# A change to a kernel

A Trainium2 kernel in raw Bass. Each change is traced through the code before it is run; then its result is given, and at the end why.

## The inputs

From the reference program:

~~~python
kernel_name = 'mk_xattn_ffn_d1_seqx_r4_a3f61a'
~~~

The reference program's inputs, by name, type and shape:

~~~text
x: float32 [2, 1024, 256]
ctx_1024: float32 [2, 64, 256]
L0_xattn_Wq: float32 [256, 16, 64]
L0_xattn_Wk: float32 [256, 16, 64]
L0_xattn_Wv: float32 [256, 16, 64]
L0_xattn_Wth1: float32 [16, 16]
L0_xattn_Wth2: float32 [16, 16]
L0_xattn_Wo: float32 [16, 64, 256]
L0_ffn_centroids: float32 [8, 256]
L0_ffn_ln_g: float32 [256]
L0_ffn_ln_b: float32 [256]
L0_ffn_w1: float32 [8, 256, 1024]
L0_ffn_b1: float32 [8, 1024]
L0_ffn_w2: float32 [8, 1024, 256]
L0_ffn_b2: float32 [8, 256]
~~~

## The kernel

This version passes the check below. Parts that the changes do not touch are left out, as marked.

~~~python
import concourse.bass as bass
from concourse import mybir
from contextlib import ExitStack
P = 128
B, Q, C = 2, 1024, 256
K, H, D = 64, 16, 64
T = B * Q // P
CC = C // P
HD = H * D
K8 = 8
KG = K // K8
GROUPS = B * KG
COLS = H * K
E, F = 8, 1024
FC = F // P
CAP = B * Q // E
ST = CAP // P
ROUNDS, BITS = 8, 4
NT = 2 ** BITS
# ... lines 20 to 25 stand in the diff
LO = 16
EPS = 1e-5
WARM, BUSY = 12, 3
TAKEN = -3.0e38
# ... lines 30 to 36 stand in the diff
    rows_dram = nc.dram_tensor("rows_scratch", (B * Q, 2 * C), f32, kind="Internal").ap()
    with ExitStack() as top:
        def sb(name, shape, dt=f32, ctx=top):
            return ctx.enter_context(nc.sbuf_tensor(name, shape, dt))
        def sem(name):
            return top.enter_context(nc.semaphore(name))
        pair = [top.enter_context(nc.psum_tensor(f"pair{i}", [P, 1024], f32)) for i in range(4)]
        bank = [pair[i // 2][:, i % 2 * 512:(i % 2 + 1) * 512] for i in range(8)]
        cst = sb("cst", [P, C_END])
        ics = sb("ics", [P, ROUNDS + 1], i32)
# ... lines 47 to 49 left out
        ones_b = sb("ones_b", [P, 4 * P], bf16)
# ... lines 51 to 63 left out
        wneg = sb("wneg", [P, HD // P])
# ... lines 65 to 83 left out
        mv2 = sb("mv2", [P, 2, 2])
        sc = sb("sc", [P, 2, 8])
        S = sb("S", [P, E, T])
        M = sb("M", [P, NT, T])
        cmpb = sb("cmpb", [P, T2 * P], bf16)
        cntb = sb("cntb", [P, 1], bf16)
        ok = sb("ok", [P, NT])
        acc = sb("acc", [P, 2])
# ... lines 92 to 97 stand in the diff
        Htk = sb("Htk", [P, T, LO], f32r)
        Rt = sb("Rt", [LO, LO], f32r)
        Rx = sb("Rx", [P, LO])
# ... lines 101 to 115 left out
        w2s = sb("w2s", [P, 2, FC, C])
        with ExitStack() as tiles:
            pr = sb("pr", [P, 2, COLS], f32, tiles)
            pT = sb("pT", [P, 2, 2, COLS], f32r, tiles)
            x1 = sb("x1", [P, 2, C], f32, tiles)
# ... lines 121 to 127 stand in the diff
        s_wm, s_wcA, s_wcD = sem("wq_mean"), sem("wq_centred_act"), sem("wq_centred_dve")
        s_xTh, s_xTs = sem("xT_high"), sem("xT_rest")
        s_gc, s_gm, s_cent = sem("gain_centroids"), sem("their_means"), sem("centred_centroids")
        s_lg, s_mx, s_sub, s_exp = sem("logits_made"), sem("max_made"), sem("max_subtracted"), sem("exp_made")
        s_sum, s_rc, s_pn, s_pnD = sem("sum_made"), sem("recip_made"), sem("probs_made"), sem("last_probs_half_made")
        s_pT, s_pTh, s_pTs = sem("probs_transposed"), sem("probsT_high"), sem("probsT_rest")
        s_pv, s_x1, s_bn2, s_mv2 = sem("attn_made"), sem("x1_made"), sem("x1_stats"), sem("x1_mean_var")
        s_ln, s_yn, s_res = sem("ln_steps"), sem("yn_made"), sem("residual_made")
        s_row = [sem("row_stored_even"), sem("row_stored_odd")]
        s_yT, s_yTs, s_scp, s_sc = sem("yn_transposed"), sem("ynT_copied"), sem("scores_in_psum"), sem("scores_made")
        r_m, r_tr, r_cnt, r_tot = sem("masked_scores"), sem("scores_spread"), sem("counted"), sem("totals_made")
        r_j, r_int, r_neg, r_bits, r_cand = (sem("r_" + n) for n in ("sum", "sum_int", "neg", "bits", "cand"))
        r_ge, r_inc, r_rank, r_sel = sem("r_ge"), sem("r_inc"), sem("r_rank"), sem("r_sel")
        r_slt, r_slot, r_hl, r_pen1, r_pen, r_mpre = (sem("r_" + n) for n in ("slt", "slot", "hl", "pen1", "pen", "mpre"))
# ... lines 142 to 147 stand in the diff
        e_g = [sem(f"gathered{i}") for i in range(GB * ST)]
        e_gT, e_yT, e_yl, e_h, e_hs = sem("rows_transposed"), sem("rowsT_copied"), sem("rowsT_rest"), sem("hidden_in_psum"), sem("hidden_made")
        e_o, e_rb, e_fin = sem("expert_out"), sem("residual_bias"), sem("rows_final")
        e_out = [sem(f"rows_scattered{i}") for i in range(GB * ST)]
        block = top.enter_context(nc.Block())
        def wait(eng, s, val):
            if isinstance(val, int) and val <= 0:
                return
            eng.wait_ge(s, val)
        def wait_alone(eng, s, val):
            wait(eng, s, val)
            if not isinstance(val, int):
                eng.nop(nofuse=True)
        def steps(eng, first, loop_from, loop_to, last, step):
            for i in range(first, loop_from):
                step(i, i % 2)
            with eng.Fori(loop_from, loop_to - 1, 2) as i:
                step(i, loop_from % 2)
                step(i + 1, 1 - loop_from % 2)
            for i in range(loop_to, last):
# ... lines 168 to 173 stand in the diff
            return (u - lag) % 2
        A_FIRST, A_LOOP, A_LOOP_END, A_LAST = -1, 5, 15, T + 4
        DRAIN = T
        SLOTS = E + 3
        W1_PARTS = 4
        def is_last(t):
            return isinstance(t, int) and t == T - 1
        def probs_bank(t, g):
            return bank[g] if is_last(t) else bank[4 + g]
        def attn_bank(t):
# ... lines 184 to 189 stand in the diff
                                     ALU.mult)
        def search_bank(k):
            return bank[6 + k % 2]
        def state(k, col):
            return bank[7 - k % 2][:, col:col + 1].bitcast(i32)
# ... lines 195 to 206 left out
        def wait_copied(eng, f):
# ... lines 208 to 233 left out
        def _(sp):
            sp.dma_start(ctx_s[:], ctxT.rearrange("(c p) n -> p c n", p=P)).then_inc(s_in["ctx"], 16)
            sp.dma_start(wk_s[:], wk.rearrange("(c p) n -> p c n", p=P)).then_inc(s_in["wk"], 16)
            sp.dma_start(wv_s[:], wv.rearrange("(c p) n -> p c n", p=P)).then_inc(s_in["wv"], 16)
            for h in range(2):
                sp.dma_start(wqT_s[:, 4 * h:4 * h + 4, :],
                             wqT.rearrange("(j p) n -> p j n", p=P)[:, 4 * h:4 * h + 4, :]).then_inc(s_in[f"wq{h}"], 16)
            sp.dma_start(cst[:], consts).then_inc(s_in["cst"], 16)
            sp.dma_start(wo_s[:], wo.rearrange("(j p) n -> p j n", p=P)).then_inc(s_in["wo"], 16)
            sp.dma_start(xs[:], x.rearrange("(t p) c -> p t c", p=P)).then_inc(s_in["x"], 16)
            sp.dma_start(xTs[:], xT.rearrange("(c p) n -> p c n", p=P)).then_inc(s_in["xT"], 16)
            sp.dma_start(ics[:], iconsts).then_inc(s_in["small"], 16)
# ... lines 246 to 251 stand in the diff
            for e in range(2):
                sp.dma_start(w1s[:, e], w1[e].rearrange("(c p) f -> p c f", p=P)).then_inc(e_w1[e], 16)
                sp.dma_start(w2s[:, e], w2[e].rearrange("(c p) f -> p c f", p=P)).then_inc(e_w2[e], 16)
            def store_row(s, u):
                t = s - 4
                if live(t):
                    v = par(t, u, 4)
                    wait(sp, s_yn, t + 1)
# ... lines 260 to 269 stand in the diff
        def _(pool):
            for o, src in ((0, wth1), (1, wth2T)):
                for k in range(K8):
# ... lines 273 to 284 stand in the diff
                wait(pool, s_mv2, t + 1)
                wait(pool, s_yn, t - 1)
                wait(pool, s_sc, t - 1)
                wait_alone(pool, s_res, t - 1)
                n = 5 * t
                nc.gpsimd.tensor_scalar(col[0], var, 1.0, EPS, ALU.mult, ALU.add).then_inc(s_ln, 1)
                nc.gpsimd.tensor_scalar(col[1], var, 1.0 + EPS, EPS * EPS, ALU.mult, ALU.add).then_inc(s_ln, 1)
# ... lines 292 to 294 left out
                nc.gpsimd.tensor_scalar(sc[:, v, 4:6], sc[:, v, 2:4], m, -1.0, ALU.mult, ALU.mult).then_inc(s_ln, 1)
                nc.gpsimd.tensor_scalar(col[6], col[2], 1.0, 1.0, ALU.mult, ALU.add).then_inc(s_ln, 1)
            def attn(s, u):
# ... lines 298 to 308 left out
                if live(t):
                    v = par(t, u, 1)
                    wait(pool, s_exp, t + 1)
                    wait_alone(pool, s_rc, t + 1)
                    normalise(nc.gpsimd, v, 0, KG).then_inc(s_pn, 1)
# ... lines 314 to 325 stand in the diff
            def token_rows(e):
                pool.wait_ge(r_hoh, e + 1)
                if e > 0:
                    pool.wait_ge(r_R, e)
                nc.gpsimd.tensor_tensor(Htk[:], Hoh[:], tok.unsqueeze(2).to_broadcast([P, T, LO]), ALU.mult).then_inc(r_htk, 1)
            def gather(e):
                b = e % GB
                pool.wait_ge(r_idx, e + 1)
                for a in range(ST):
                    if e >= GB:
                        pool.wait_ge(e_out[ST * b + a], 16 * (e // GB))
                    pool.indirect_dma_start(
                        out=G[:, b, a, :], out_offset=None, in_=rows_dram,
                        in_offset=bass.IndirectOffsetOnAxis(ap=idx[:, e, a:a + 1], axis=0),
                    ).then_inc(e_g[ST * b + a], 16)
            def w1_rest(e, v, part):
                if part == 0:
                    pool.wait_ge(e_w1h, e + 1)
                c, half = part // 2, slice(part % 2 * F // 2, (part % 2 + 1) * F // 2)
                nc.gpsimd.tensor_tensor(w1p[:, 1, v, c, half], w1s[:, v, c, half], w1p[:, 0, v, c, half].bitcast(f32),
                                        ALU.subtract).then_inc(e_w1l, 1)
            def y_rest(e, v):
                for c in range(CC):
                    pool.wait_ge(e_yT, 4 * e + 2 * c + 2)
                    nc.gpsimd.tensor_tensor(yT[:, 1, v, c, :], yF[:, c, :], yT[:, 0, v, c, :].bitcast(f32),
                                            ALU.subtract).then_inc(e_yl, 1)
            def bias(e):
                b = e % GB
                for a in range(ST):
                    pool.wait_ge(e_g[ST * b + a], 16 * (e // GB + 1))
                    nc.gpsimd.tensor_tensor(G[:, b, a, C:], G[:, b, a, C:], b2s[:, e, :], ALU.add).then_inc(e_rb, 1)
            def scatter(e):
                b = e % GB
                for a in range(ST):
                    pool.wait_ge(e_fin, ST * e + a + 1)
                    pool.indirect_dma_start(
                        out=out, out_offset=bass.IndirectOffsetOnAxis(ap=idx[:, e, a:a + 1], axis=0),
# ... lines 363 to 381 stand in the diff
        def _(act):
            def mixed_high(f):
                act.wait_ge(s_fill, f + 1)
                nc.scalar.activation(mixed(f, 0), fill_bank(f)[:], ACT.Copy).then_inc(s_evA, 1)
            def x_high(t, v):
                nc.scalar.activation(xTp[:, 0, v, :].rearrange("p (c n) -> p c n", c=CC), xTs[:, :, ds(t * P, P)],
                                     ACT.Copy).then_inc(s_xTh, 1)
            def centre(h):
                act.wait_ge(s_wm, 2 * h + 2)
                for j in (4 * h + 2, 4 * h + 3):
                    nc.scalar.activation(wqT_s[:, j, :], wqT_s[:, j, :], ACT.Identity, bias=wneg[:, j:j + 1]).then_inc(s_wcA, 1)
            for f in range(LATE):
# ... lines 394 to 396 left out
                if f == 20:
                    act.wait_ge(s_in["cst"], 16)
# ... lines 399 to 414 left out
            def store_rows(t, v):
# ... lines 416 to 418 left out
                nc.scalar.activation(row[:, v, 0:C], x1[:, v, :], ACT.Identity, scale=sc[:, v, 3:4],
                                     bias=sc[:, v, 5:6]).then_inc(s_yn, 1)
                wait(act, s_ln, 5 * t + 5)
                nc.scalar.activation(row[:, v, C:], x1[:, v, :], ACT.Identity, scale=sc[:, v, 6:7],
                                     bias=sc[:, v, 4:5]).then_inc(s_res, 1)
# ... lines 424 to 471 left out
            def rows(e, v):
                act.wait_ge(e_gT, ST * (e + 1))
                if e > 0:
                    act.wait_ge(e_yl, CC * e)
                if e >= 2:
                    act.wait_ge(e_h, FC // 2 * (e - 1))
                for c in range(CC):
                    for to in (yF[:, c, :], yT[:, 0, v, c, :]):
                        nc.scalar.activation(to, bank[0][:, c * CAP:(c + 1) * CAP], ACT.Identity,
                                             scale=gbs[:, 0, c:c + 1], bias=gbs[:, 1, c:c + 1]).then_inc(e_yT, 1)
            def hidden(e, v, g):
                act.wait_ge(e_h, FC // 2 * e + g + 1)
                if e >= 2 and g == 0:
                    act.wait_ge(e_o, ST * (e - 1))
                for h in range(2):
                    f = 2 * g + h
                    nc.scalar.activation(hT[:, v, f, :], bank[1 + g % 2][:, h * CAP:(h + 1) * CAP], ACT.Gelu_apprx_tanh,
                                         bias=b1s[:, e * FC + f:e * FC + f + 1]).then_inc(e_hs, 1)
            act.wait_ge(s_in["small"], 64)
            act.wait_ge(s_sc, T)
            for v in range(2):
# ... lines 493 to 511 stand in the diff
            def mixed_rest(f):
                dve.wait_ge(s_evA, MIXED // 2 + f - MIXED + 1)
                nc.vector.tensor_tensor(mixed(f, 1), fill_bank(f)[:], mixed(f, 0).bitcast(f32), ALU.subtract).then_inc(s_evD, 1)
            def centre(h):
                q = slice(4 * h, 4 * h + 4)
                dve.wait_ge(s_in[f"wq{h}"], 16)
                nc.vector.tensor_reduce(wneg[:, q], wqT_s[:, q, :], AX.X, ALU.add).then_inc(s_wm, 1)
                dve.wait_ge(s_wm, 2 * h + 1)
                nc.vector.tensor_scalar(wneg[:, q], wneg[:, q], -1.0 / C, None, ALU.mult).then_inc(s_wm, 1)
                dve.wait_ge(s_wm, 2 * h + 2)
                for j in (4 * h, 4 * h + 1):
                    nc.vector.tensor_scalar(wqT_s[:, j, :], wqT_s[:, j, :], wneg[:, j:j + 1], None, ALU.add).then_inc(s_wcD, 1)
            def x_stats(t):
                dve.wait_ge(s_in["x"], 16)
                nc.vector.bn_stats(bst[:, t, :], xs[:, t, :]).then_inc(s_bn1, 1)
            def x_variance(h):
# ... lines 528 to 531 left out
                half = slice(h * T // 2, (h + 1) * T // 2)
# ... lines 533 to 649 left out
            normalise(nc.vector, x % 2, 0, KG // 2).then_inc(s_pnD, 1)
# ... lines 651 to 659 left out
            x1_stats(x, x % 2)
            x1_variance(x, x % 2)
# ... lines 662 to 679 stand in the diff
            def digit(k, r):
                return state(k, A_SHI + r) if r < DIRECT else acc[:, r % 2:r % 2 + 1].bitcast(i32)
            def before(k, r):
                return state(k, A_NEG) if r == 0 else state(k, A_BITS + (r - 1) % 2)
            def keep(k, r):
# ... lines 685 to 691 stand in the diff
                dve.wait_ge(r_j, n + 1)
                if r < DIRECT:
                    nc.vector.tensor_copy(state(k, A_SHI + r), acc[:, r:r + 1]).then_inc(r_int, 1)
# ... lines 695 to 705 stand in the diff
                b = e % GB
                dve.wait_ge(e_o, ST * e + a + 1)
                dve.wait_ge(e_rb, ST * e + a + 1)
                nc.vector.tensor_tensor(G[:, b, a, C:], bank[4 + a][:, 0:C], G[:, b, a, C:], ALU.add).then_inc(e_fin, 1)
# ... lines 710 to 716 stand in the diff
                    dve.wait_ge(r_pen, k)
                    dve.wait_ge(r_rank, k)
# ... lines 719 to 721 left out
                nc.vector.tensor_tensor_scan(INC[:], ones_v, GE[:], 0.0, ALU.mult, ALU.add).then_inc(r_inc, 1)
                if k > 0:
                    dve.wait_ge(r_pen, k)
                nc.vector.scalar_tensor_tensor(pen, GE[:, 0:T], TAKEN, pen, ALU.mult, ALU.add).then_inc(r_pen1, 1)
                dve.wait_ge(r_pen1, k + 1)
                if k + 1 < E:
                    nc.vector.tensor_tensor(Mpre, S[:, k + 1, :], pen, ALU.add).then_inc(r_mpre, 1)
                rank = search_bank(k)[:, A_RANK:A_RANK + 2 * T]
                dve.wait_ge(r_rank, k + 1)
                nc.vector.scalar_tensor_tensor(SEL[:], rank[:, T:], float(CAP), GE[:, T:], ALU.is_lt, ALU.mult).then_inc(r_sel, 1)
# ... lines 732 to 738 left out
            def slots(k):
                dve.wait_ge(r_slt, 2 * k + 2)
                nc.vector.scalar_tensor_tensor(slot, slt_v, -1.0, SLT[:], ALU.add, ALU.add).then_inc(r_slot, 1)
                nc.vector.scalar_tensor_tensor(pen, SEL[:], TAKEN, pen, ALU.mult, ALU.add).then_inc(r_pen, 1)
            def halves(k):
                dve.wait_ge(r_slot, k + 1)
                nc.vector.tensor_scalar(shl[1], slot, 4, None, ALU.arith_shift_right).then_inc(r_hl, 1)
                nc.vector.tensor_scalar(shl[0], slot, 15, None, ALU.bitwise_and).then_inc(r_hl, 1)
            def one_hot(k, half, to, s):
                if k > 0:
                    dve.wait_ge(r_R, k)
                dve.wait_ge(r_hl, 2 * k + 2)
                nc.vector.tensor_tensor(to[:], iota.unsqueeze(1).to_broadcast([P, T, LO]),
                                        shl[half].unsqueeze(2).to_broadcast([P, T, LO]), ALU.is_equal).then_inc(s, 1)
            def indices(k):
                dve.wait_ge(r_Rx, k + 1)
                nc.vector.tensor_tensor(Rx[:], bank[3][:, 32:32 + LO], smask, ALU.mult).then_inc(r_Rxm, 1)
                dve.wait_ge(r_Rxm, k + 1)
                with nc.allow_low_precision(reason="whole numbers below 2048"):
                    nc.vector.tensor_reduce(idx[:, k, :], Rx[:].rearrange("p (a b) -> p a b", a=ST), AX.X,
# ... lines 759 to 788 stand in the diff
        @block.tensor
        def _(pe):
            def mm(out_, l, r, start, stop):
                return nc.tensor.matmul(out_, l, r, start=start, stop=stop)
            def mm3(out_, l, r, start, stop):
                mm(out_, l(0), r(0), start, False)
                mm(out_, l(0), r(1), False, False)
                return mm(out_, l(1), r(0), False, stop)
# ... lines 797 to 799 left out
            pe.wait_ge(s_in["ctx"], 16)
            f = 0
            for w, name in ((wk_s, "wk"), (wv_s, "wv")):
                pe.wait_ge(s_in[name], 16)
# ... lines 804 to 857 left out
            def x1_transposed(t, v):
# ... lines 859 to 862 left out
                if not is_last(t):
                    wait(pe, s_sc, t)
# ... lines 865 to 867 left out
            def scores(t, v):
                wait(pe, s_yTs, t + 1)
                for c in range(CC):
                    last = mm(score_bank(t)[:, C:C + E], yTs[:, v, c * P:(c + 1) * P], gcent[:, c, :], c == 0, c == CC - 1)
                last.then_inc(s_scp, 1)
            def factor(t, i, g):
                return Bm[:, i, ds(t // (T // B) * KG + g, 1), :].rearrange("p g c -> p (g c)")
            def attn_high(t, v):
                for g in range(KG):
                    pe.wait_ge(s_pTh, 2 * t + g // 4 + 1)
                    for i in range(2):
                        mm(attn_bank(t)[:, 0:C], pT[:, 0, v, g * P:(g + 1) * P], factor(t, i, g), g == 0 and i == 0, False)
            def attn_rest(t, v):
                for g in range(KG):
                    pe.wait_ge(s_pTs, 2 * t + g // 4 + 1)
                    last = mm(attn_bank(t)[:, 0:C], pT[:, 1, v, g * P:(g + 1) * P], factor(t, 0, g), False, g == KG - 1)
                last.then_inc(s_pv, 1)
            def attn(s, u):
                t = s - 2
                if live(t):
# ... lines 888 to 891 left out
                    for g in range(2):
                        wait(pe, s_pTs, 2 * (t - 1) + g + 1)
# ... lines 894 to 914 left out
                if isinstance(s, int) and s == 2:
# ... lines 916 to 921 left out
                    for c in range(CC):
                        last = mm(bank[7][:, C + E:C + 2 * E], gbs[:, 1, c:c + 1].to_broadcast([P, P]), cent[:, c, :],
                                  c == 0, c == CC - 1)
                    last.then_inc(s_gm, 1)
                t = s - 2
                if live(t):
                    v = par(t, u, 2)
                    wait(pe, s_x1, t)
                    for g in range(KG):
                        wait(pe, s_pTs, 2 * t + g // 4 + 1)
                        last = mm3(bank[6][:, 0:C], lambda i: pT[:, i, v, g * P:(g + 1) * P],
                                   lambda i: factor(t, i, g), g == 0, g == KG - 1)
                    last.then_inc(s_pv, 1)
                t = s - 3
                if live(t):
                    scores(t, par(t, u, 3))
            steps(pe, A_FIRST, A_LOOP, A_LOOP_END, DRAIN, attn)
            x, y, z = T - 1, T - 2, T - 3
            pe.wait_ge(s_pn, y + 1)
            for g in range(2):
                pe.wait_ge(s_pTs, 2 * z + g + 1)
# ... lines 943 to 960 left out
            pe.wait_ge(s_sc, T)
            pe.wait_ge(r_init, 3)
            def spread_scores(k):
                pe.wait_ge(r_m, k + 1)
                for j in range(T2):
# ... lines 966 to 973 stand in the diff
                pe.wait_ge(r_ge, 2 * k + 2)
                mm(rank, tri_b[:], GE[:], True, False)
                pe.wait_ge(r_inc, k + 1)
                mm(rank, ones_b[:, 0:P], INC[:], False, True).then_inc(r_rank, 1)
            def tokens(k):
                pe.wait_ge(r_htk, k + 1)
                pe.wait_ge(r_loh, k + 1)
                for t in range(T):
                    last = mm(bank[3][0:LO, 0:LO], Loh[:, t, :], Htk[:, t, :], t == 0, t == T - 1)
                last.then_inc(r_R, 1)
            def spread(k):
                pe.wait_ge(r_Rt, k + 1)
                mm(bank[3][:, 32:32 + LO], exp_r[:], Rt[:], True, True).then_inc(r_Rx, 1)
            def rows(e, a):
                b = e % GB
                if e > 0 and a == 0:
                    pe.wait_ge(e_yT, 4 * e)
                pe.wait_ge(e_g[ST * b + a], 16 * (e // GB + 1))
                for c in range(CC):
                    last = nc.tensor.transpose(bank[0][:, c * CAP + a * P:c * CAP + (a + 1) * P],
                                               G[:, b, a, c * P:(c + 1) * P], ident)
                last.then_inc(e_gT, 1)
# ... lines 996 to 998 left out
            def up(e, f):
                v, g, q = e % 2, f // 2, f % 2
                if f == 0:
                    pe.wait_ge(e_w1l, W1_PARTS * (e + 1))
                if q == 0:
                    if g >= 2:
                        pe.wait_ge(e_hs, FC * e + 2 * (g - 1))
                    elif e > 0:
                        pe.wait_ge(e_hs, FC * (e - 1) + 2 * (g + 3))
                for c in range(CC):
                    if f == 0:
                        pe.wait_ge(e_yl, CC * e + c + 1)
                    last = mm3(bank[1 + g % 2][:, q * CAP:(q + 1) * CAP], lambda i: w1p[:, i, v, c, f * P:(f + 1) * P],
                               lambda i: yT[:, i, v, c, :], c == 0, c == CC - 1)
                if q == 1:
                    last.then_inc(e_h, 1)
            def down(e, n):
                v, a, f = e % 2, n // FC, n % FC
                if n == 0:
                    pe.wait_ge(e_w2[v], 16 * (e // 2 + 1))
                if f == 0 and e > 0:
                    pe.wait_ge(e_fin, ST * (e - 1) + a + 1)
                if a == 0:
                    pe.wait_ge(e_hs, FC * e + f + 1)
# ... lines 1023 to 1057 stand in the diff
                    ranks(k)
# ... lines 1059 to 1065 stand in the diff
    from concourse import mybir as mb
    from concourse.bass_utils import run_bass_kernel_spmd as run
    a = {k: np.asarray(v) for k, v in inputs.items()}
    g, b = a["L0_ffn_ln_g"], a["L0_ffn_ln_b"]
    consts = np.zeros((P, C_END), np.float32)
    p = np.arange(P)
# ... lines 1072 to 1084 left out
    consts[:, C_W + NT // 2] *= -7.0
    consts[:LO, C_EX:C_EX + P] = np.arange(LO)[:, None] == p % LO
    ic = np.zeros((P, ROUNDS + 1), np.int64)
    for r in range(ROUNDS):
        ic[:, r] = np.maximum(p // NS, r == 0) << (32 - BITS * (r + 1))
    ic[:, 0] = np.where(ic[:, 0] >= 2 ** 31, ic[:, 0] ^ 2 ** 31, ic[:, 0] ^ (2 ** 32 - 1))
# ... lines 1091 to 1096 stand in the diff
        "ctxT": a["ctx_1024"].reshape(B * K, C).T,
        "wqT": a["L0_xattn_Wq"].transpose(1, 2, 0).reshape(HD, C),
        "wk": a["L0_xattn_Wk"].reshape(C, HD),
        "wv": a["L0_xattn_Wv"].reshape(C, HD),
        "wo": a["L0_xattn_Wo"].reshape(HD, C),
        "wth1": a["L0_xattn_Wth1"],
        "wth2T": a["L0_xattn_Wth2"].T,
        "centT": a["L0_ffn_centroids"].T,
        "gb": np.stack([g.reshape(CC, P).T, b.reshape(CC, P).T], 1).reshape(P, 2 * CC),
        "w1": a["L0_ffn_w1"],
        "b1": a["L0_ffn_b1"].reshape(E * FC, P).T,
        "w2": a["L0_ffn_w2"],
# ... lines 1109 to 1114 stand in the diff
    args = [nc.dram_tensor(n + "_dram", arrays[n + "_dram"].shape, mb.dt.from_np(arrays[n + "_dram"].dtype),
                           kind="ExternalInput").ap() for n in _NAMES]
    out = nc.dram_tensor("out_dram", (B * Q, C), mb.dt.float32, kind="ExternalOutput").ap()
    build(nc, *args, out)
    r = run(nc, [arrays], core_ids=[0])
    return r.results[0]["out_dram"].reshape(B, Q, C)
~~~

## The check

Each version is built for the chip and then run in the instruction-level simulator with its race detector on. The run must end, and the outputs must be finite and agree with the reference within bounds. A version can fail by a data race, a semaphore race, a deadlock, NaN or inf, wrong values, a read of memory that it has not written, or a refusal by the build. The simulator fills memory that was never written with NaN and refuses most reads of bytes that still belong to an earlier tile.

## Change 1, to the kernel above

~~~diff
--- before.py
+++ after.py
@@ -20,6 +20,7 @@
 NS = P // NT
 T2 = T // NS
 DIRECT = 2
+FIRST = 2 ** (DIRECT * BITS)
 GB = 4
 BASE = 2.0 ** 23
 BASE_BITS = 0x4B000000
@@ -30,7 +31,7 @@
 C_ID, C_TRI, C_I8, C_IOTA, C_TOK, C_SM, C_EX, C_W, C_OH, C_END = 0, 128, 256, 264, 280, 296, 312, 440, 568, 584
 V_ONE, V_PEN, V_MPRE, V_SLT, V_SLOT, V_SHL = 64, 96, 112, 128, 144, 160
 A_TOT, A_RANK, A_CAND, A_BITS, A_NEG, A_SHI = 256, 288, 336, 338, 340, 342
-def build(nc, x, xT, ctxT, wqT, wk, wv, wo, wth1, wth2T, centT, gb, w1, b1, w2, b2, consts, iconsts, out):
+def build(nc, x, xT, ctxT, wqT, wk, wv, wo, wth1, wth2T, centT, gb, w1, b1, w2, b2, consts, iconsts, digits, out):
     f32, f32r, bf16, i32 = mybir.dt.float32, mybir.dt.float32r, mybir.dt.bfloat16, mybir.dt.int32
     ALU, ACT, AX = mybir.AluOpType, mybir.ActivationFunctionType, mybir.AxisListType
     ds = bass.ds
@@ -92,6 +93,10 @@
         GE = sb("GE", [P, 2 * T], bf16)
         INC = sb("INC", [P, 2 * T], bf16)
         SEL = sb("SEL", [P, T])
+        dig = sb("dig", [P, 2, FIRST])
+        hist = sb("hist", [P, FIRST], bf16)
+        atleast = sb("atleast", [P, FIRST], bf16)
+        ok1 = sb("ok1", [P, FIRST])
         SLT = sb("SLT", [P, T])
         Loh = sb("Loh", [P, T, LO], f32r)
         Hoh = sb("Hoh", [P, T, LO])
@@ -121,7 +126,7 @@
             row = sb("row", [P, 2, 2 * C], f32, tiles)
             yTs = sb("yTs", [P, 2, C], f32, tiles)
         w1p = sb("w1p", [P, 2, 2, CC, F], f32r)
-        s_in = {n: sem("in_" + n) for n in ("cst", "ctx", "wk", "wv", "wq0", "wq1", "wo", "rep", "small", "x", "xT", "b2")}
+        s_in = {n: sem("in_" + n) for n in ("cst", "ctx", "wk", "wv", "wq0", "wq1", "wo", "rep", "small", "x", "xT", "b2", "dig")}
         s_consts, s_ones, s_mix = sem("consts_made"), sem("ones_made"), sem("mix_made")
         s_fill, s_evA, s_evD = sem("bank_filled"), sem("filled_copied_act"), sem("filled_copied_dve")
         s_bn1, s_mv1, s_ve1, s_r1 = sem("x_stats"), sem("x_mean_var"), sem("x_var_eps"), sem("x_rstd")
@@ -142,6 +147,7 @@
         r_loh, r_hoh, r_htk, r_init = sem("r_loh"), sem("r_hoh"), sem("r_htk"), sem("r_init")
         r_R, r_Rt, r_Rx, r_Rxm = sem("r_R"), sem("r_Rt"), sem("r_Rx"), sem("r_Rxm")
         r_idx = sem("r_idx")
+        r_hist, r_hist0, r_first, r_firstj, r_firsts, r_atl = (sem("r_" + n) for n in ("hist", "hist_cleared", "first_totals", "first_sum", "first_state", "at_least"))
         e_w1 = [sem("w1_even"), sem("w1_odd")]
         e_w1h, e_w1l = sem("w1_high"), sem("w1_rest")
         e_w2 = [sem("w2_even"), sem("w2_odd")]
@@ -168,6 +174,8 @@
                 step(i, i % 2)
         def live(t, n=T):
             return not isinstance(t, int) or 0 <= t < n
+        def first_part(e):
+            return 6 if e == 0 else 4
         def searches(k):
             return 0 <= k < E - 1
         def par(t, u, lag):
@@ -184,6 +192,8 @@
             return bank[2] if is_last(t) else bank[6]
         def score_bank(t):
             return bank[3] if is_last(t) else bank[7]
+        def count_bytes(eng, t):
+            return eng.scalar_tensor_tensor(hist[:], dig[:, 0, :], S[:, 0, ds(t, 1)], hist[:], ALU.is_le, ALU.add)
         def normalise(eng, v, first, end):
             p4 = pr[:, v, :].rearrange("p (g i k) -> p g i k", g=KG, i=H)[:, first:end]
             return eng.tensor_tensor(p4, p4, rs[:, v, :].unsqueeze(1).unsqueeze(3).to_broadcast([P, end - first, H, K8]),
@@ -246,6 +256,7 @@
             sp.dma_start(cent[:], centT.rearrange("(c p) e -> p c e", p=P)).then_inc(s_in["small"], 16)
             sp.dma_start(gbs[:], gb.rearrange("p (a c) -> p a c", a=2)).then_inc(s_in["small"], 16)
             sp.dma_start(b1s[:], b1).then_inc(s_in["small"], 16)
+            sp.dma_start(dig[:], digits.unsqueeze(0).to_broadcast([P, 2, FIRST])).then_inc(s_in["dig"], 16)
             sp.wait_ge(s_fill, FILLS)
             wait_copied(sp, FILLS - 1)
             sp.dma_start(b2s[:], b2.unsqueeze(0).to_broadcast([P, E, C])).then_inc(s_in["b2"], 16)
@@ -260,10 +271,15 @@
                     wait(sp, s_res, t + 1)
                     sp.dma_start(rows_dram[ds(t * P, P), :], row[:, v, :]).then_inc(s_row[v], 16)
             steps(sp, A_FIRST, A_LOOP, A_LOOP_END, A_LAST, store_row)
-            for e in range(2, E):
+            def load_w1(e):
                 v = e % 2
                 sp.wait_ge(e_w1l, W1_PARTS * (e - 1))
                 sp.dma_start(w1s[:, v], w1[e].rearrange("(c p) f -> p c f", p=P)).then_inc(e_w1[v], 16)
+            load_w1(2)
+            for e in range(2, E):
+                v = e % 2
+                if e + 1 < E:
+                    load_w1(e + 1)
                 sp.wait_ge(e_o, ST * (e - 1))
                 sp.dma_start(w2s[:, v], w2[e].rearrange("(c p) f -> p c f", p=P)).then_inc(e_w2[v], 16)
         @block.gpsimd
@@ -273,12 +289,21 @@
                     pool.dma_start(wrep[k:P:K8, o, :], src).then_inc(s_in["rep"], 16)
             nc.gpsimd.memset(mhalf[:], -0.5).then_inc(s_consts, 1)
             nc.gpsimd.memset(inv_c[:], 1.0 / C).then_inc(s_consts, 1)
+            nc.gpsimd.memset(hist[:], 0.0).then_inc(r_hist0, 1)
             pool.wait_ge(s_consts, 2)
+            pool.wait_ge(r_hist0, 1)
             pool.wait_ge(s_in["xT"], 16)
+            pool.wait_ge(s_in["dig"], 16)
             def x_root(h):
                 half = slice(h * T // 2, (h + 1) * T // 2)
                 pool.wait_ge(s_ve1, h + 1)
                 nc.gpsimd.tensor_tensor(r1[:, half], r1[:, half], mhalf[:, half], ALU.pow).then_inc(s_r1, 1)
+            def first_bytes(t):
+                wait(pool, s_sc, t + 1)
+                wait_alone(pool, r_hist, t)
+                nc.gpsimd.tensor_scalar(atleast[:], dig[:, 0, :], S[:, 0, ds(t, 1)], 1.0, ALU.is_le, ALU.mult).then_inc(r_atl, 1)
+                wait_alone(pool, r_atl, t + 1)
+                nc.gpsimd.tensor_tensor(hist[:], hist[:], atleast[:], ALU.add).then_inc(r_hist, 1)
             def second_norm(t, v):
                 col = [sc[:, v, n:n + 1] for n in range(7)]
                 m, var = mv2[:, v, 0:1], mv2[:, v, 1:2]
@@ -314,12 +339,18 @@
                 t = s - 3
                 if live(t):
                     second_norm(t, par(t, u, 3))
+                t = s - 4
+                if live(t):
+                    first_bytes(t)
             steps(pool, A_FIRST, A_LOOP, A_LOOP_END, DRAIN, attn)
             pool.wait_ge(s_exp, T)
             pool.wait_ge(s_rc, T)
             normalise(nc.gpsimd, (T - 1) % 2, KG // 2, KG).then_inc(s_pn, 1)
             for t in range(T - 3, T):
                 second_norm(t, t % 2)
+                if t < T - 1:
+                    first_bytes(t - 1)
+            first_bytes(T - 2)
             for v in range(2):
                 pool.wait_ge(s_row[v], 16 * T // 2)
             pool.wait_ge(s_in["b2"], 16)
@@ -363,19 +394,22 @@
                         in_=G[:, b, a, C:], in_offset=None).then_inc(e_out[ST * b + a], 16)
             for k in range(SLOTS):
                 e = k - 1
+                if k == 0:
+                    for part in range(W1_PARTS):
+                        w1_rest(0, 0, part)
                 if 0 <= e < E:
                     v = e % 2
                     token_rows(e)
-                    w1_rest(e, v, 0)
-                    w1_rest(e, v, 1)
+                    if e > 0:
+                        w1_rest(e, v, 0)
+                    gather(e)
+                    if e > 0:
+                        for part in range(1, W1_PARTS):
+                            w1_rest(e, v, part)
+                    y_rest(e, v)
+                    bias(e)
                 if 0 <= k - 3 < E:
                     scatter(k - 3)
-                if 0 <= e < E:
-                    gather(e)
-                    w1_rest(e, v, 2)
-                    w1_rest(e, v, 3)
-                    bias(e)
-                    y_rest(e, v)
             for i in range(GB * ST):
                 pool.wait_ge(e_out[i], 16 * E // GB)
         @block.scalar
@@ -493,19 +527,22 @@
                 act.wait_ge(s_row[v], 16 * T // 2)
             for k in range(SLOTS):
                 e, u = k - 2, k - 1
-                for g in range(2):
-                    if 0 <= e < E:
-                        hidden(e, e % 2, g)
+                rest = range(first_part(e) // 2, FC // 2) if 0 <= e < E else ()
+                for g in rest[:1]:
+                    hidden(e, e % 2, g)
                 if 0 <= u < E:
                     act.wait_ge(r_R, u + 1)
                     nc.scalar.activation(Rt[:], bank[3][0:LO, 0:LO], ACT.Copy).then_inc(r_Rt, 1)
-                for g in range(2, 4):
-                    if 0 <= e < E:
-                        hidden(e, e % 2, g)
+                for g in rest[1:]:
+                    hidden(e, e % 2, g)
                 if k < E:
                     w1_high(k, k % 2)
+                if k == 0:
+                    nc.scalar.activation(mv2[:, 0, 0:1], wneg[:, 0:1], ACT.Gelu_apprx_tanh)
                 if 0 <= u < E:
                     rows(u, u % 2)
+                    for g in range(first_part(u) // 2):
+                        hidden(u, u % 2, g)
         @block.vector
         def _(dve):
             nc.vector.memset(ones_b[:], 1.0).then_inc(s_ones, 1)
@@ -662,18 +699,35 @@
             score(y, y % 2)
             score(x, x % 2)
             dve.wait_ge(s_sc, T)
+            dve.wait_ge(r_hist, T - 1)
+            count_bytes(nc.vector, x).then_inc(r_hist, 1)
+            dve.wait_ge(s_sc, T)
             nc.vector.memset(bank[3][:, V_ONE:V_ONE + 2 * T], 1.0).then_inc(r_init, 1)
             nc.vector.memset(bank[3][:, V_PEN:V_PEN + T], 0.0).then_inc(r_init, 1)
             ones_v, pen, Mpre = bank[3][:, V_ONE:V_ONE + 2 * T], bank[3][:, V_PEN:V_PEN + T], bank[3][:, V_MPRE:V_MPRE + T]
             slt_v, slot = bank[3][:, V_SLT:V_SLT + T], bank[3][:, V_SLOT:V_SLOT + T].bitcast(i32)
             shl = [bank[3][:, V_SHL + h * T:V_SHL + (h + 1) * T].bitcast(i32) for h in range(2)]
             Mt = M[:, 0, :]
+            def first_two():
+                dve.wait_ge(r_first, 1)
+                nc.vector.scalar_tensor_tensor(ok1[:], bank[5][:, 0:FIRST], float(CAP), dig[:, 1, :],
+                                               ALU.is_ge, ALU.mult, accum_out=acc[:, 1:2]).then_inc(r_firstj, 1)
+                dve.wait_ge(r_firstj, 1)
+                nc.vector.tensor_copy(state(0, A_SHI + 1), acc[:, 1:2]).then_inc(r_firsts, 1)
+                nc.vector.tensor_scalar(state(0, A_NEG), ok1[:, FIRST // 2:FIRST // 2 + 1], 0.0, -1.0, ALU.is_ge,
+                                        ALU.mult).then_inc(r_firsts, 1)
+                dve.wait_ge(r_firsts, 2)
+                nc.vector.tensor_scalar(state(0, A_CAND), ics[:, DIRECT:DIRECT + 1], state(0, A_NEG), state(0, A_SHI + 1),
+                                        ALU.bitwise_xor, ALU.bitwise_xor).then_inc(r_cand, 1)
+            def first_bits():
+                nc.vector.tensor_scalar(state(0, A_BITS + 1), state(0, A_NEG), state(0, A_SHI + 1), None,
+                                        ALU.bitwise_xor).then_inc(r_bits, 1)
             def compare(k, r):
                 if r == 0:
                     dve.wait_ge(r_tr, k + 1)
                     thr = ics[:, 0:1]
                 else:
-                    dve.wait_ge(r_cand, ROUNDS * k + r)
+                    dve.wait_ge(r_cand, ROUNDS * k + r - 1)
                     thr = state(k, A_CAND)
                 nc.vector.tensor_scalar(cmpb[:], search_bank(k)[:, 0:T2 * P], thr.bitcast(f32), 0.0, ALU.is_ge, ALU.add,
                                         accum_out=cntb[:]).then_inc(r_cnt, 1)
@@ -685,7 +739,7 @@
                 nc.vector.tensor_scalar(state(k, A_BITS + r % 2), before(k, r), digit(k, r), None,
                                         ALU.bitwise_xor).then_inc(r_bits, 1)
             def narrow(k, r):
-                n = ROUNDS * k + r
+                n = ROUNDS * k + r - DIRECT
                 dve.wait_ge(r_tot, n + 1)
                 nc.vector.scalar_tensor_tensor(ok[:], search_bank(k)[:, A_TOT:A_TOT + NT], float(CAP), step_w[:, r, :],
                                                ALU.is_ge, ALU.mult, accum_out=acc[:, r % 2:r % 2 + 1]).then_inc(r_j, 1)
@@ -695,11 +749,11 @@
                 if r == 0:
                     nc.vector.tensor_scalar(state(k, A_NEG), ok[:, NT // 2:NT // 2 + 1], 0.0, -1.0, ALU.is_ge,
                                             ALU.mult).then_inc(r_neg, 1)
-                    dve.wait_ge(r_neg, k + 1)
+                    dve.wait_ge(r_neg, k)
                 else:
-                    dve.wait_ge(r_bits, (ROUNDS - 1) * k + r)
+                    dve.wait_ge(r_bits, (ROUNDS - 1) * k + r - 1)
                 if r < DIRECT:
-                    dve.wait_ge(r_int, DIRECT * k + r + 1)
+                    dve.wait_ge(r_int, DIRECT * (k - 1) + r + 1)
                 nc.vector.tensor_scalar(state(k, A_CAND), ics[:, r + 1:r + 2], before(k, r), digit(k, r),
                                         ALU.bitwise_xor, ALU.bitwise_xor).then_inc(r_cand, 1)
             def final(e, a):
@@ -710,7 +764,7 @@
             def select(k):
                 if searches(k):
                     th = state(k, A_CAND).bitcast(f32).to_broadcast([P, T])
-                    dve.wait_ge(r_cand, ROUNDS * (k + 1))
+                    dve.wait_ge(r_cand, ROUNDS * (k + 1) - 1)
                     nc.vector.tensor_tensor(GE[:, 0:T], Mt, th, ALU.is_gt).then_inc(r_ge, 1)
                     nc.vector.tensor_tensor(GE[:, T:], Mt, th, ALU.is_equal).then_inc(r_ge, 1)
                 else:
@@ -759,30 +813,32 @@
                                             ALU.add).then_inc(r_idx, 1)
             nc.vector.tensor_copy(M[:], S[:, 0, :].unsqueeze(1).to_broadcast([P, NT, T])).then_inc(r_m, 1)
             dve.wait_ge(r_init, 3)
+            first_two()
             for k in range(SLOTS):
                 u = k - 1
+                if 0 <= u < E:
+                    slots(u)
+                    halves(u)
+                    one_hot(u, 1, Hoh, r_hoh)
                 for r in range(ROUNDS):
-                    if searches(k):
+                    counted = searches(k) and not (k == 0 and r < DIRECT)
+                    if counted:
                         compare(k, r)
-                        if r > 0:
+                        if k == 0 and r == DIRECT:
+                            first_bits()
+                        elif r > 0:
                             keep(k, r - 1)
-                    if 0 <= u < E:
-                        if r == 0:
-                            slots(u)
-                            halves(u)
-                        if r == 1:
-                            one_hot(u, 1, Hoh, r_hoh)
-                        if r == 2:
-                            one_hot(u, 0, Loh, r_loh)
-                    if r == 3 and 0 <= k - 3 < E:
+                    if r == 0 and 0 <= u < E:
+                        one_hot(u, 0, Loh, r_loh)
+                    if r == 1 and 0 <= u < E:
+                        indices(u)
+                    if r == 2 and 0 <= k - 3 < E:
                         final(k - 3, 1)
-                    if r == 3 and 0 <= u < E:
-                        indices(u)
-                    if r == 7 and 0 <= k - 2 < E:
+                    if r == 3 and k == E - 1:
+                        select(k)
+                    if r == 5 and 0 <= k - 2 < E:
                         final(k - 2, 0)
-                    if r == 4 and k == E - 1:
-                        select(k)
-                    if searches(k):
+                    if counted:
                         narrow(k, r)
                 if searches(k):
                     select(k)
@@ -966,8 +1022,11 @@
                     col = M[:].rearrange("p n (s j) -> p j (n s)", j=T2)[:, j, :]
                     last = nc.tensor.transpose(search_bank(k)[:, j * P:(j + 1) * P], col, ident)
                 last.then_inc(r_tr, 1)
+            def first_totals():
+                pe.wait_ge(r_hist, T)
+                mm(bank[5][:, 0:FIRST], ones_b[:, 0:P], hist[:], True, True).then_inc(r_first, 1)
             def total(k, r):
-                pe.wait_ge(r_cnt, ROUNDS * k + r + 1)
+                pe.wait_ge(r_cnt, ROUNDS * k + r - DIRECT + 1)
                 mm(search_bank(k)[:, A_TOT:A_TOT + NT], cntb[:].to_broadcast([P, P]), oh_b[:], True, True).then_inc(r_tot, 1)
             def ranks(k):
                 rank = search_bank(k)[:, A_RANK:A_RANK + 2 * T]
@@ -1023,35 +1082,48 @@
                 last = mm(bank[4 + a][:, 0:C], hT[:, v, f, a * P:(a + 1) * P], w2s[:, v, f, :], f == 0, f == FC - 1)
                 if f == FC - 1:
                     last.then_inc(e_o, 1)
-            UP = {1: (0, 2), 2: (2, 4), 3: (4, 6), 4: (6, 8)}
-            DOWN = {5: (0, 3), 6: (3, 6), 7: (6, 9), 8: (9, 12), 9: (12, 14)}
+            UP_FIRST = ({7: (0, 2), 8: (2, 4), 9: (4, 6)}, {8: (0, 2), 9: (2, 4)})
+            UP_REST = ({0: (6, 8)}, {0: (4, 6), 1: (6, 8)})
+            DOWN = ({1: (0, 2), 2: (2, 4), 3: (4, 7), 4: (7, 9), 5: (9, 12), 6: (12, 14), 7: (14, 16)},
+                    {2: (0, 3), 3: (3, 6), 4: (6, 9), 5: (9, 12), 6: (12, 14), 7: (14, 16)})
             def expert_part(k, gap):
-                e = k - 2
+                e, later = k - 2, min(max(k - 2, 0), 1)
                 if 0 <= e < E:
-                    for f in range(*UP.get(gap, (0, 0))):
+                    for f in range(*UP_REST[later].get(gap, (0, 0))):
                         up(e, f)
-                    for n in range(*DOWN.get(gap, (0, 0))):
+                        list_of_tokens(k, gap, f % 2)
+                    for n in range(*DOWN[later].get(gap, (0, 0))):
                         down(e, n)
-                if gap == 0 and 0 <= e - 1 < E:
-                    for n in range(14, 16):
-                        down(e - 1, n)
+                        if gap == 1:
+                            list_of_tokens(k, gap, n % 2)
+                u, later = k - 1, min(max(k - 1, 0), 1)
+                if 0 <= u < E:
+                    for f in range(*UP_FIRST[later].get(gap, (0, 0))):
+                        up(u, f)
+            def list_of_tokens(k, gap, half):
+                u = k - 1
+                if gap == 1 and 0 <= u < E:
+                    if half == 0:
+                        tokens(u)
+                    else:
+                        spread(u)
+            first_totals()
             spread_scores(0)
             for k in range(SLOTS):
                 u = k - 1
                 for r in range(ROUNDS):
                     expert_part(k, r)
-                    if searches(k):
+                    if k == 1 and r == 1:
+                        tokens(u)
+                        spread(u)
+                    if searches(k) and not (k == 0 and r < DIRECT):
                         total(k, r)
                     if 0 <= u < E:
-                        if r == 2:
-                            tokens(u)
-                        if r == 3:
-                            spread(u)
-                        if r in (6, 7):
-                            rows(u, r - 6)
-                    if k == 1 and r >= 3:
+                        if r in (4, 5):
+                            rows(u, r - 4)
+                    if k == 1 and 2 <= r <= 6:
                         keep_busy()
-                    if r == 4 and k == E - 1:
+                    if r == 3 and k == E - 1:
                         ranks(k)
                 expert_part(k, 8)
                 if searches(k):
@@ -1059,7 +1131,7 @@
                 expert_part(k, 9)
                 if searches(k + 1):
                     spread_scores(k + 1)
-_NAMES = ["x", "xT", "ctxT", "wqT", "wk", "wv", "wo", "wth1", "wth2T", "centT", "gb", "w1", "b1", "w2", "b2", "consts", "iconsts"]
+_NAMES = ["x", "xT", "ctxT", "wqT", "wk", "wv", "wo", "wth1", "wth2T", "centT", "gb", "w1", "b1", "w2", "b2", "consts", "iconsts", "digits"]
 def kernel(**inputs):
     import numpy as np
     import concourse.bacc as bacc
@@ -1091,6 +1163,13 @@
     for r in range(DIRECT + 1, ROUNDS + 1, 2):
         ic[:, r] ^= BASE_BITS
     iconsts = ic.astype(np.uint32).view(np.int32)
+    byte = np.arange(FIRST, dtype=np.int64) << 24
+    low = np.where(byte >= 2 ** 31, byte ^ 2 ** 31, byte ^ (2 ** 32 - 1))
+    low[0] = low[1]
+    step = np.full(FIRST, 2.0 ** 24, np.float32)
+    step[0] = 0.0
+    step[FIRST // 2] = -(FIRST // 2 - 1) * 2.0 ** 24
+    digits = np.stack([low.astype(np.uint32).view(np.float32), step])
     arrays = {
         "x": a["x"].reshape(B * Q, C),
         "xT": a["x"].reshape(B * Q, C).T,
@@ -1109,6 +1188,7 @@
         "b2": a["L0_ffn_b2"],
         "consts": consts,
         "iconsts": iconsts,
+        "digits": digits,
     }
     arrays = {k + "_dram": np.ascontiguousarray(v) for k, v in arrays.items()}
     nc = bacc.Bacc("TRN2", target_bir_lowering=False, num_devices=1)
~~~

### Trace

1. The hunks in order.
- Constants: `FIRST = 2 ** (DIRECT * BITS)` = 256, and a `digits` argument.
- New SBUF: `dig` [P,2,256] f32, `hist` and `atleast` [P,256] bf16, `ok1` [P,256] f32.
- New semaphores: `s_in["dig"]`, `r_hist`, `r_hist0`, `r_first`, `r_firstj`, `r_firsts`, `r_atl`.
- Helpers: `first_part`, `count_bytes`.
- SP: loads `dig`, and runs the w1 loads one expert earlier.
- Pool: clears `hist`, adds `first_bytes`, and reorders w1_rest, gather, y_rest, bias and scatter.
- ACT: moves early `hidden` groups into the previous slot and adds a dummy gelu into `mv2`.
- DVE: counts token tile 15, adds `first_two` and `first_bits`, changes semaphore thresholds, skips rounds 0 and 1 of k=0, and moves the slot work.
- PE: adds `first_totals` into `bank[5][:, 0:256]`, changes the `r_cnt` thresholds and the UP/DOWN schedule.
- Host: builds `digits`.

2. Coverage of the histogram. T = 16. Pool runs `steps(pool, -1, 5, 15, 16, attn)`, and `t = s - 4` gives `first_bytes` 0..11. The tail loop t=13,14,15 gives 12 and 13, then `first_bytes(T - 2)` gives 14. That is 15 increments of `r_hist`. DVE has `dve.wait_ge(r_hist, T - 1)` = 15, then its own `count_bytes` raises it to 16, and PE waits for `T` = 16. The counts agree.

3. Are `hist` and `atleast` ordered on Pool? The Trainium skill (GPSIMD reference) says that Pool order is not a barrier between Q7 cores. `wait_alone(pool, r_hist, t)` precedes the write of `atleast`, and `wait_alone(pool, r_atl, t + 1)` precedes the add. For t=0 the `r_hist` wait is skipped, but `pool.wait_ge(r_hist0, 1)` and `pool.wait_ge(s_in["dig"], 16)` stand before. `S[:,0,t]` is covered by `s_sc >= t+1`. These accesses are ordered, including the hand-over to DVE at 15.

4. Could the new `s_sc` wait in Pool close a cycle? At step s it asks for score s-4, whose `second_norm` ran at step s-1. The next step's `second_norm(s-2)` asks for the same `s_sc` value s-3. The exact place of `score` in the DVE steps is left out; in the tail, `score(y)` and `score(x)` precede the final count. The printed lines show no cycle.

5. Arithmetic of the digits. `low[128]` is +0.0, `low[127]` has bits 0x80FFFFFF, and `low[0] = low[1]` avoids a NaN. For a positive threshold byte b, the accumulated steps are (b-1) - 127 = b - 128, times 2^24. For a negative one they are b times 2^24, with `A_NEG` = -1. Every partial sum is a small multiple of 2^24, exact in fp32, and the final ones fit int32. Per-partition counts stay at or below 16, exact in bf16. The values are sound.

6. Bank 5 in `first_totals`. It was a probability bank for tiles up to 14; tile 15 used banks 0 and 1. PE has passed `s_sc >= T` and `r_hist >= T`. `first_two` reads bank 5 after `r_first >= 1`. `down` writes bank 5 only from k=2. No overlap remains there.

7. Semaphore counts in the search.
- `r_cand`: `first_two` makes 1, and rounds 2..7 of k=0 make 6, so 7. `compare(0,2)` waits for 1, `compare(0,3)` for 2, `select(0)` for 7, `compare(1,1)` for 8.
- `r_bits`: `first_bits` 1 plus keeps 2..6 gives 6 for k=0. `narrow(0,2)` waits for 1, and `narrow(1,1)` for 7.
- `r_cnt` and `r_tot`: `total(0,2)` waits for 1, `narrow(0,2)` has n=0 and waits for 1.
- `r_neg` at k=1 is 1 and `r_int` at k=1, r=0 is 1.
All are consistent with the skipped rounds.

8. Which waits disappear with rounds 0 and 1 of k=0? The loop has `counted = searches(k) and not (k == 0 and r < DIRECT)`, so `compare(0, 0)` is never emitted. That instruction's branch was
`if r == 0: dve.wait_ge(r_tr, k + 1)`.
The first search instruction is now `compare(0, 2)`, which takes the other branch: `dve.wait_ge(r_cand, 1)`. It reads `search_bank(0)[:, 0:T2 * P]`, which is `bank[6][:, 0:256]`.

9. Who writes those bytes? On PE, `first_totals()` comes first, then `spread_scores(0)`, whose two transposes fill `bank[6][:, 0:128]` and `[128:256]`, with `last.then_inc(r_tr, 1)`. Does another signal reach DVE after the transposes? `r_first` is attached to the matmul of `first_totals`, issued before them. `r_firstj`, `r_firsts` and `r_cand` = 1 are all raised by DVE itself. `r_init >= 3` is awaited by PE before the transposes and cannot stand for their end. The first later PE signal is `r_tot` from `total(0, 2)`, which itself waits for the `r_cnt` increment of `compare(0, 2)`.

10. Is there an unseen DVE wait between? `compare`, `first_two`, `first_bits` and the loop from `tensor_copy(M[:]...)` through `compare(k, r)` are printed whole. For k=0, u=-1, so `slots`, `one_hot` and `indices` do not run. DVE therefore starts reading bank 6 after r_cand=1, while PE may still be transposing into the same bank and quadrants. The Trainium skill (PSUM) says engines are independent there and that a TensorE write against a VectorE read of one bank and quadrant is a collision. A stale read would also give wrong counts, but the absent order itself is a data race on `bank[6]`.

11. Later k: `compare(k, 0)` for k=1..6 still waits `r_tr >= k+1`, so only k=0 is exposed.

12. Remaining places. The list of tokens: k=1 calls `tokens` and `spread` directly; k=2 calls them at down n=0 and 1; k=3 on at up f=6 and 7, after ACT's `hidden(e,2)` can complete from gap 0. `indices(u)` at r=1 waits `r_Rx`, which PE raises before `total(k,1)`. `gather(e)` waits for scatters of e-4, issued in an earlier slot. ACT's dummy write to `mv2` follows `act.wait_ge(s_row[v], 128)`, after every `second_norm`. `load_w1(e+1)` waits `e_w1l >= 4*e`, so the stage buffer of e-1 is consumed. None of these fails by the printed lines.

13. Weighing: the counts and the digit mathematics hold. The one fault is the lost `r_tr` wait before `compare(0, 2)`, with no ordering on any schedule, and the detector should meet it at the first search round. Wrong values would only be a consequence. The forecast is a data race on PSUM bank 6.

Verdict before the run: it fails with a data race (chance of passing: 4 in 100).

### Result

The version failed with a data race.

~~~text
PsumBankConflict: PSUM bank conflict (core 0): DVE READ(pair3) and the earlier PE WRITE(pair3) both use PSUM bank 6, partitions 0-31, and nothing orders them: the earlier instruction is PE instruction #995 and engine DVE is only synchronized with PE instructions through #993.
Prior Instruction I-3573 :  PE Matmult out=[dt.float32@pair3_set+128:[[1024, 128], [1, 128]]] in=[dt.float32@cst_set:[[584, 128], [1, 128]], dt.float32@M_set+1:[[256, 128], [2, 128]]] start_tensor_calc=True stop_tensor_calc=True is_transpose=True tile_size=(128, 128) tile_position=(0, 0)  update:S[scores_spread]++1
Current Instruction I-1606 : DVE TensorScalarPtr wait:S[r_cand]>=1 out=[dt.bfloat16@cmpb_set:[[256, 128], [1, 256]], dt.bfloat16@cntb_set:[[1, 128], [1, 1]]] in=[dt.float32@pair3_set:[[1024, 128], [1, 256]], dt.float32@pair3_set+848:[[1024, 128], [1, 1]], 0] op0=AluOpType.is_ge reverse0=False op1=AluOpType.add reverse1=False apply_transpose=False is_tensor_scalar_addr=False is_scalar_tensor_tensor=False is_tensor_tensor_scan=False negate_second_output=False  update:S[counted]++1
~~~

## Trying a fix

Steps 8 to 10 found this fault: PE instruction #995 is the last transpose of `spread_scores(0)`, I-1606 is `compare(0, 2)`, and DVE knows PE only through #993. The repair puts the missing `r_tr` wait before that first counted round.

~~~diff
--- before.py
+++ after.py
@@ -728,4 +728,6 @@
                     thr = ics[:, 0:1]
                 else:
+                    if k == 0 and r == DIRECT:
+                        dve.wait_ge(r_tr, 1)
                     dve.wait_ge(r_cand, ROUNDS * k + r - 1)
                     thr = state(k, A_CAND)
~~~

The one increment of `r_tr` for k=0 sits on the second transpose, so the wait for 1 covers both writes of bank 6. PE reaches it after `r_first`, `r_m` and `r_init`, all raised without `compare(0, 2)`, so no cycle arises and later counts stay the same. The remaining risk is a second fault in the moved expert and token work, where some waits are left out. The printed orders there close, which makes a pass likely. Chance of passing: 86 in 100.

The patched version passed the check.

The run confirms that waiting for `r_tr` at `compare(0, 2)` closes the missing order and that no second fault shows; the patched version was not run on a chip. The patch cures the fault and gives up only the unsafe overlap of that read with the transposes. A wait on `r_tr` in front of the search loop would also mend it, but would hold the count no more safely.

## Why change 1 failed

Two engines on one PSUM bank and quadrant must be ordered, as the message and the Trainium skill's PSUM page have it. Before the change, round 0 of search 0 made the wait on `r_tr` and later rounds inherited it. The page says that hardware does not arbitrate: an overlap raises `PSUM_COLLISION` and can corrupt the read. A read that came wholly before the transposes would raise no collision but would take stale data. A chip would be exposed to either, depending on the timing; neither version was run on one.

The trace in hindsight. Steps 8 to 10 decided it, and they hold: the wait that went with round 0, the DVE-only origin of `r_cand` = 1, and `r_first` being raised before the transposes. Recounted: 15 Pool increments of `r_hist` plus one from DVE make 16, search 0 gives 7 `r_cand` and 6 `r_bits`, and `T2 * P` is 256 columns.

Step 4 rested partly on left-out DVE lines. The patched version ran to its end and passed, so no deadlock lies there, and the changed counts of step 7 and the places of step 12 hold in the simulator.

To carry over. When a change skips the first rounds of a loop, list the waits that only those rounds made, and check for each that the first remaining access to the same memory is still ordered, directly or through a chain of waits, after the completion of the access that the lost wait covered.
